# A change to a kernel

A Trainium2 kernel in Tile for eight cores. Each change is traced through the code before it is run; then its result is given, and at the end why.

## The inputs

From the reference program:

~~~python
kernel_name = 'mk_xattn_ffn_d1_seqx_r8_6848a2'
~~~

The reference program's inputs, by name, type and shape, before any split over the cores:

~~~text
x: bfloat16 [4, 256, 256]
ctx_1024: bfloat16 [4, 256, 128]
L0_xattn_in_proj_w: bfloat16 [256, 128]
L0_xattn_conv_w: bfloat16 [256, 4]
L0_xattn_conv_b: bfloat16 [256]
L0_xattn_x_proj_w: bfloat16 [40, 256]
L0_xattn_dt_proj_w: bfloat16 [256, 8]
L0_xattn_dt_proj_b: bfloat16 [256]
L0_xattn_A_log: bfloat16 [256, 16]
L0_xattn_D: bfloat16 [256]
L0_ffn_w_gate: bfloat16 [256, 8]
L0_ffn_w1: bfloat16 [8, 256, 512]
L0_ffn_w3: bfloat16 [8, 256, 512]
L0_ffn_w2: bfloat16 [8, 512, 256]
~~~

## The kernel

This version passes the check below.

~~~python
import concourse.bass as bass
import concourse.tile as tile
from concourse import mybir
from concourse.replica_groups import get_cc_xor_peer_info
F32 = mybir.dt.float32
BF16 = mybir.dt.bfloat16
ACT = mybir.ActivationFunctionType
ALU = mybir.AluOpType
GROUPS = [list(range(8))]
def input_shard_spec():
    ab = ("core_a", "core_b")
    return {
        "x": (ab, "hbm", None),
        "ctx_1024": (ab, None, None),
        "L0_xattn_dt_proj_w": ("hbm", None),
        "L0_xattn_dt_proj_b": ("hbm",),
        "L0_xattn_A_log": ("hbm", None),
        "L0_xattn_D": ("hbm",),
    }
def kernel(tc: tile.TileContext, ins: dict, outs: list) -> None:
    nc = tc.nc
    out = outs[0]
    pid = nc.vector.partition_id()
    half = nc.vector.snap(pid % 2)
    other = nc.vector.snap(1 - half)
    with (
        tc.sbuf_pool(name="const", bufs=1) as cp,
        tc.sbuf_pool(name="work", bufs=2) as wp,
        tc.psum_pool(name="pbig", bufs=2) as pbig,
        tc.psum_pool(name="py", bufs=1) as py,
        tc.psum_pool(name="pt", bufs=3) as pt,
    ):
        def big(name):
            return pbig.tile([128, 2, 512], F32, name=name, tag="big")
        def small(shape, dtype, name):
            return pt.tile(shape, dtype, name=name, tag="small")
        ctx_sb = cp.tile([128, 2, 128], BF16, name="ctx_sb")
        win_sb = cp.tile([128, 2, 128], BF16, name="win_sb")
        cw_sb = cp.tile([128, 2, 4], BF16, name="cw_sb")
        cb_sb = cp.tile([128, 2], BF16, name="cb_sb")
        xpw_sb = cp.tile([40, 256], BF16, name="xpw_sb")
        dtw_sb = cp.tile([128, 8], BF16, name="dtw_sb")
        dtb_sb = cp.tile([128, 1], BF16, name="dtb_sb")
        alog_sb = cp.tile([128, 16], BF16, name="alog_sb")
        d_sb = cp.tile([128, 1], BF16, name="d_sb")
        x_sb = cp.tile([128, 256], BF16, name="x_sb")
        wg_sb = cp.tile([128, 2, 8], BF16, name="wg_sb")
        w1_sb = cp.tile([128, 8, 2, 512], BF16, name="w1_sb")
        w3_sb = cp.tile([128, 8, 2, 512], BF16, name="w3_sb")
        w2_sb = cp.tile([128, 8, 4, 256], BF16, name="w2_sb")
        nc.sync.dma_start(out=ctx_sb[:], in_=ins["ctx_1024"][0].rearrange("(c p) d -> p c d", p=128))
        nc.scalar.dma_start(out=win_sb[:], in_=ins["L0_xattn_in_proj_w"].rearrange("(c p) d -> p c d", p=128))
        nc.gpsimd.dma_start(out=cw_sb[:], in_=ins["L0_xattn_conv_w"].rearrange("(c p) k -> p c k", p=128))
        nc.sync.dma_start(out=xpw_sb[:], in_=ins["L0_xattn_x_proj_w"][:])
        nc.scalar.dma_start(out=dtw_sb[:], in_=ins["L0_xattn_dt_proj_w"][:])
        nc.gpsimd.dma_start(out=cb_sb[:], in_=ins["L0_xattn_conv_b"].rearrange("(c p) -> p c", p=128))
        nc.sync.dma_start(out=x_sb[:], in_=ins["x"][0])
        nc.gpsimd.dma_start(out=dtb_sb[:], in_=ins["L0_xattn_dt_proj_b"].rearrange("(p o) -> p o", o=1))
        nc.gpsimd.dma_start(out=alog_sb[:], in_=ins["L0_xattn_A_log"][:])
        nc.gpsimd.dma_start(out=d_sb[:], in_=ins["L0_xattn_D"].rearrange("(p o) -> p o", o=1))
        nc.gpsimd.dma_start(out=wg_sb[:], in_=ins["L0_ffn_w_gate"].rearrange("(k p) e -> p k e", p=128))
        for e in range(8):
            nc.sync.dma_start(out=w1_sb[:, e], in_=ins["L0_ffn_w1"][e].rearrange("(k p) i -> p k i", p=128))
            nc.sync.dma_start(out=w3_sb[:, e], in_=ins["L0_ffn_w3"][e].rearrange("(k p) i -> p k i", p=128))
            nc.sync.dma_start(out=w2_sb[:, e], in_=ins["L0_ffn_w2"][e].rearrange("(k p) i -> p k i", p=128))
        ident = cp.tile([128, 128], BF16, name="ident")
        nc.gpsimd.memset(ident[:], 0.0)
        nc.gpsimd.affine_select(out=ident[:], in_=ident[:], compare_op=ALU.not_equal, fill=1.0, base=0,
                                pattern=[[-1, 128]], channel_multiplier=1)
        slide = cp.tile([128, 248], BF16, name="slide")
        nc.vector.memset(slide[:], 0.0)
        with nc.allow_low_precision(reason="0/1 selector"):
            nc.vector.tensor_reduce(out=slide[:, 120:128], in_=ident[:].rearrange("p (n k) -> p k n", k=8),
                                    axis=mybir.AxisListType.X, op=ALU.add)
        gsel = cp.tile([128, 16], BF16, name="gsel")
        with nc.allow_low_precision(reason="0/1 selector"):
            nc.vector.tensor_reduce(out=gsel[:], in_=ident[:].rearrange("p (g k) -> p g k", k=8),
                                    axis=mybir.AxisListType.X, op=ALU.add)
        mhalf = cp.tile([128, 1], F32, name="mhalf")
        nc.vector.memset(mhalf[:], -0.5)
        hT = cp.tile([128, 260], BF16, name="hT")
        nc.vector.memset(hT[:, 0:4], 0.0)
        dA_bufs = []
        for i in range(3):
            t = cp.tile([128, 2, 256], F32, name=f"dA{i}")
            nc.gpsimd.memset(t[:], 0.0)
            dA_bufs.append(t)
        recv_x = cp.tile([128, 128], BF16, name="recv_x")
        recv_o = cp.tile([128, 7, 256], BF16, name="recv_o")
        nc.gpsimd.memset(recv_o[:], 0.0)
        st0 = cp.tile([128, 6], F32, name="st0")
        mv0 = cp.tile([128, 2], F32, name="mv0")
        nc.vector.bn_stats(out=st0[:], in_=x_sb[:])
        nc.vector.bn_aggr(out=mv0[:], in_=st0[:])
        ve0 = cp.tile([128, 1], F32, name="ve0")
        rs0 = cp.tile([128, 1], F32, name="rs0")
        nb0 = cp.tile([128, 1], F32, name="nb0")
        nc.vector.tensor_scalar(out=ve0[:], in0=mv0[:, 1:2], scalar1=1e-5, scalar2=None, op0=ALU.add)
        nc.gpsimd.tensor_tensor(out=rs0[:], in0=ve0[:], in1=mhalf[:], op=ALU.pow)
        nc.vector.tensor_scalar(out=nb0[:], in0=mv0[:, 0:1], scalar1=rs0[:], scalar2=-1.0, op0=ALU.mult, op1=ALU.mult)
        sz = cp.tile([128, 256], BF16, name="sz")
        hT_ps = small([128, 256], BF16, "hT_ps")
        for c in range(2):
            nc.tensor.transpose(hT_ps[:, c * 128:(c + 1) * 128], ctx_sb[:, c, :], ident[:])
        nc.vector.tensor_copy(hT[:, 3:259], hT_ps[:])
        wk = cp.tile([128, 2, 4, 128], BF16, name="wk")
        wk_ps = big("wk_ps")
        for c in range(2):
            dg = wp.tile([128, 4, 128], BF16, name="dg")
            nc.vector.tensor_tensor(out=dg[:], in0=ident[:].unsqueeze(1).to_broadcast([128, 4, 128]),
                                    in1=cw_sb[:, c, :].unsqueeze(2).to_broadcast([128, 4, 128]), op=ALU.mult)
            nc.tensor.matmul(wk_ps[:, c, :], lhsT=win_sb[:, c, :], rhs=dg[:].rearrange("p k e -> p (k e)"),
                             start=True, stop=True)
        nc.scalar.copy(wk[:, 0].rearrange("p k e -> p (k e)"), wk_ps[:, 0, :])
        nc.vector.tensor_copy(wk[:, 1].rearrange("p k e -> p (k e)"), wk_ps[:, 1, :])
        xc_ps = big("xc_ps")
        u = cp.tile([128, 2, 256], BF16, name="u")
        for c in range(2):
            for k in range(4):
                nc.tensor.matmul(xc_ps[:, c, 0:256], lhsT=wk[:, c, k, :], rhs=hT[:, k:k + 256],
                                 start=(k == 0), stop=(k == 3))
            nc.scalar.activation(u[:, c, :], xc_ps[:, c, 0:256], ACT.Silu, bias=cb_sb[:, c:c + 1])
        nc.scalar.activation(sz[:], x_sb[:], ACT.Silu, bias=nb0[:], scale=rs0[:])
        tp_ps = small([128, 512], BF16, "tp_ps")
        for c in range(2):
            nc.tensor.transpose(tp_ps[:, c * 40:(c + 1) * 40], xpw_sb[:, c * 128:(c + 1) * 128], ident[0:40, 0:40])
        nc.tensor.transpose(tp_ps[0:8, 128:256], dtw_sb[:], ident[:])
        xpT = cp.tile([128, 2, 40], BF16, name="xpT")
        dtT = cp.tile([8, 128], BF16, name="dtT")
        nc.vector.tensor_copy(xpT[:].rearrange("p c k -> p (c k)"), tp_ps[:, 0:80])
        nc.vector.tensor_copy(dtT[:], tp_ps[0:8, 128:256])
        m_ps = small([128, 2, 128], F32, "m_ps")
        for c in range(2):
            nc.tensor.matmul(m_ps[:, c, :], lhsT=xpw_sb[0:8, c * 128:(c + 1) * 128], rhs=dtT[:], start=True, stop=True)
        m_sb = cp.tile([128, 2, 128], BF16, name="m_sb")
        nc.vector.tensor_copy(m_sb[:], m_ps[:])
        bw = cp.tile([128, 2, 2, 128], BF16, name="bw")
        for c in range(2):
            nc.vector.tensor_copy(
                bw[:, c].rearrange("p t (n k) -> p (t n) k", k=8),
                xpT[:, c, 8:40].unsqueeze(2).to_broadcast([128, 32, 8]))
        am = cp.tile([128, 16, 8], BF16, name="am")
        e8m = cp.tile([128, 8], BF16, name="e8m")
        nc.vector.tensor_copy(e8m[:], slide[:, 120:128])
        nc.vector.tensor_tensor(out=am[:], in0=alog_sb[:].unsqueeze(2).to_broadcast([128, 16, 8]),
                                in1=e8m[:].unsqueeze(1).to_broadcast([128, 16, 8]), op=ALU.mult)
        a_ps = small([128, 16], F32, "a_ps")
        nc.tensor.matmul(a_ps[:], lhsT=am[:].rearrange("p n k -> p (n k)"), rhs=gsel[:], start=True, stop=True)
        arep = cp.tile([128, 16], F32, name="arep")
        nc.scalar.activation(arep[:], a_ps[:], ACT.Exp)
        nc.vector.tensor_scalar(out=arep[:], in0=arep[:], scalar1=-1.0, scalar2=None, op0=ALU.mult)
        dd = cp.tile([128, 128], BF16, name="dd")
        nc.vector.tensor_tensor(out=dd[:], in0=ident[:], in1=d_sb[:].to_broadcast([128, 128]), op=ALU.mult)
        sel = cp.tile([128, 16, 16, 8], BF16, name="sel")
        nc.gpsimd.tensor_copy(sel[:], ident[:].rearrange("p (g k) -> p g k", k=8).unsqueeze(2).to_broadcast([128, 16, 16, 8]))
        v_ps = small([128, 256], F32, "v_ps")
        for c in range(2):
            nc.tensor.matmul(v_ps[:], lhsT=m_sb[:, c, :], rhs=u[:, c, :], start=(c == 0), stop=(c == 1))
        sp1 = cp.tile([128, 256], F32, name="sp1")
        nc.vector.tensor_scalar(out=sp1[:], in0=v_ps[:], scalar1=dtb_sb[:], scalar2=30.0, op0=ALU.add, op1=ALU.min)
        nc.scalar.activation(sp1[:], sp1[:], ACT.Exp)
        nc.scalar.activation(sp1[:], sp1[:], ACT.Ln, bias=1.0)
        uo = cp.tile([128, 256], BF16, name="uo")
        nc.vector.tensor_copy(uo[:], u[:, bass.ds(half, 1), :])
        dd2 = cp.tile([128, 2, 256], BF16, name="dd2")
        nc.vector.scalar_tensor_tensor(out=dd2[:, 0, :], in0=v_ps[:], scalar=dtb_sb[:], in1=sp1[:], op0=ALU.add, op1=ALU.max)
        nc.vector.tensor_tensor(out=dd2[:, 1, :], in0=dd2[:, 0, :], in1=uo[:], op=ALU.mult)
        bc_ps = small([128, 2, 256], F32, "bc_ps")
        for t in range(2):
            for c in range(2):
                nc.tensor.matmul(bc_ps[:, t, :], lhsT=bw[:, c, t, :], rhs=u[:, c, :], start=(c == 0), stop=(c == 1))
        bc = cp.tile([128, 2, 256], BF16, name="bc")
        nc.scalar.copy(bc[:], bc_ps[:])
        y_ps = py.tile([128, 256], F32, name="y_ps")
        nc.tensor.matmul(y_ps[:], lhsT=dd[:], rhs=uo[:], start=True, stop=False)
        for q in range(8):
            rep = big("rep")
            dA = dA_bufs[q % 3]
            for i in range(2):
                g = 2 * q + i
                nc.tensor.matmul(rep[:, i, :], lhsT=sel[:, g].rearrange("p n k -> p (n k)"),
                                 rhs=dd2[:].rearrange("p t l -> p (t l)"), start=True, stop=True)
            for i in range(2):
                g = 2 * q + i
                nc.scalar.activation(dA[:, i, 1:256], rep[:, i, 1:256], ACT.Exp, scale=arep[:, g:g + 1])
            b_t = wp.tile([128, 2, 256], BF16, name="b_t", bufs=3)
            du = wp.tile([128, 2, 256], BF16, name="du", bufs=3)
            nc.scalar.copy(du[:], rep[:, :, 256:512])
            nc.gpsimd.tensor_tensor(out=b_t[:], in0=du[:],
                                    in1=bc[:, 0, :].unsqueeze(1).to_broadcast([128, 2, 256]), op=ALU.mult)
            s = wp.tile([128, 2, 256], BF16, name="s", bufs=3)
            nc.vector.tensor_tensor_scan(out=s[:].rearrange("p g l -> p (g l)"), data0=dA[:].rearrange("p g l -> p (g l)"),
                                         data1=b_t[:].rearrange("p g l -> p (g l)"), initial=0.0, op0=ALU.mult, op1=ALU.add)
            cs = wp.tile([128, 2, 256], BF16, name="cs", bufs=3)
            nc.vector.tensor_tensor(out=cs[:], in0=s[:], in1=bc[:, 1, :].unsqueeze(1).to_broadcast([128, 2, 256]), op=ALU.mult)
            for i in range(2):
                g = 2 * q + i
                nc.tensor.matmul(y_ps[:], lhsT=slide[:, 120 - 8 * g:248 - 8 * g], rhs=cs[:, i, :],
                                 start=False, stop=(g == 15))
        g_own = cp.tile([128, 128], BF16, name="g_own")
        g_oth = cp.tile([128, 128], BF16, name="g_oth")
        nc.vector.tensor_tensor(out=g_oth[:], in0=y_ps[:, bass.ds(other * 128, 128)], in1=sz[:, bass.ds(other * 128, 128)], op=ALU.mult)
        nc.vector.tensor_tensor(out=g_own[:], in0=y_ps[:, bass.ds(half * 128, 128)], in1=sz[:, bass.ds(half * 128, 128)], op=ALU.mult)
        res = cp.tile([128, 256], BF16, name="res")
        with tc.collective(replica_groups=GROUPS, shared_outs=[recv_x[:], recv_o[:]], sems=2) as cc:
            sx, so = cc.sems
            for arm in tc.SwitchCoreId([mybir.EngineType.Pool], n=128):
                peer = get_cc_xor_peer_info(arm.logical, 1)
                cc.remote_dma(recv_x[:], g_oth[:], remote_sem=sx, pid=peer.peer_pid, routing_id=peer.peer_routing_id, dma_engine_mask=peer.peer_dma_mask)
                cc.wait_inc(sx, bin(peer.peer_dma_mask).count("1"), acquire=[recv_x[:]])
            x2 = cp.tile([128, 256], F32, name="x2")
            tr_ps = small([128, 2, 128], BF16, "tr_ps")
            nc.tensor.transpose(tr_ps[:, 0, :], g_own[:], ident[:])
            nc.tensor.transpose(tr_ps[:, 1, :], recv_x[:], ident[:])
            nc.vector.tensor_tensor(out=x2[:, bass.ds(half * 128, 128)], in0=tr_ps[:, 0, :], in1=x_sb[:, bass.ds(half * 128, 128)], op=ALU.add)
            nc.vector.tensor_tensor(out=x2[:, bass.ds(other * 128, 128)], in0=tr_ps[:, 1, :], in1=x_sb[:, bass.ds(other * 128, 128)], op=ALU.add)
            st1 = cp.tile([128, 6], F32, name="st1")
            mv1 = cp.tile([128, 2], F32, name="mv1")
            ve1 = cp.tile([128, 1], F32, name="ve1")
            rs1 = cp.tile([128, 1], F32, name="rs1")
            nc.vector.bn_stats(out=st1[:], in_=x2[:])
            nc.vector.bn_aggr(out=mv1[:], in_=st1[:])
            nc.vector.tensor_scalar(out=ve1[:], in0=mv1[:, 1:2], scalar1=1e-5, scalar2=None, op0=ALU.add)
            nc.gpsimd.tensor_tensor(out=rs1[:], in0=ve1[:], in1=mhalf[:], op=ALU.pow)
            xn = cp.tile([128, 256], BF16, name="xn")
            nc.vector.tensor_scalar(out=xn[:], in0=x2[:], scalar1=mv1[:, 0:1], scalar2=rs1[:], op0=ALU.subtract, op1=ALU.mult)
            xt_ps = small([128, 2, 128], BF16, "xt_ps")
            for k in range(2):
                nc.tensor.transpose(xt_ps[:, k, :], xn[:, k * 128:(k + 1) * 128], ident[:])
            xT = cp.tile([128, 2, 128], BF16, name="xT")
            nc.vector.tensor_copy(xT[:], xt_ps[:])
            lg_ps = small([128, 8], F32, "lg_ps")
            for k in range(2):
                nc.tensor.matmul(lg_ps[:], lhsT=xT[:, k, :], rhs=wg_sb[:, k, :], start=(k == 0), stop=(k == 1))
            th = cp.tile([128, 8], F32, name="th")
            nc.scalar.activation(th[:], lg_ps[:], ACT.Tanh, scale=1.0 / 30.0)
            m8 = cp.tile([128, 8], F32, name="m8")
            nc.vector.max(out=m8[:], in_=th[:])
            nm = cp.tile([128, 1], F32, name="nm")
            nc.vector.tensor_scalar(out=nm[:], in0=m8[:, 0:1], scalar1=-15.0, scalar2=None, op0=ALU.mult)
            t2 = cp.tile([128, 8], F32, name="t2")
            nc.scalar.activation(t2[:], th[:], ACT.Tanh, scale=15.0, bias=nm[:])
            den = cp.tile([128, 8], F32, name="den")
            nc.vector.tensor_scalar(out=den[:], in0=t2[:], scalar1=-1.0, scalar2=1.0, op0=ALU.mult, op1=ALU.add)
            nc.vector.reciprocal(out=den[:], in_=den[:])
            pr = cp.tile([128, 8], F32, name="pr")
            psum_ = cp.tile([128, 1], F32, name="psum_")
            nc.vector.scalar_tensor_tensor(out=pr[:], in0=t2[:], scalar=1.0, in1=den[:], op0=ALU.add, op1=ALU.mult, accum_out=psum_[:])
            rp = cp.tile([128, 1], F32, name="rp")
            nc.vector.reciprocal(out=rp[:], in_=psum_[:])
            mk = cp.tile([128, 8], F32, name="mk")
            nc.vector.tensor_scalar(out=mk[:], in0=th[:], scalar1=m8[:, 1:2], scalar2=rp[:], op0=ALU.is_ge, op1=ALU.mult)
            wt = cp.tile([128, 8], F32, name="wt")
            nc.vector.tensor_tensor(out=wt[:], in0=mk[:], in1=pr[:], op=ALU.mult)
            acc = x2
            for e in range(8):
                ab = big("ab")
                for j in range(4):
                    for k in range(2):
                        nc.tensor.matmul(ab[:, 0, j * 128:(j + 1) * 128], lhsT=w1_sb[:, e, k, j * 128:(j + 1) * 128],
                                         rhs=xT[:, k, :], start=(k == 0), stop=(k == 1))
                for j in range(4):
                    for k in range(2):
                        nc.tensor.matmul(ab[:, 1, j * 128:(j + 1) * 128], lhsT=w3_sb[:, e, k, j * 128:(j + 1) * 128],
                                         rhs=xT[:, k, :], start=(k == 0), stop=(k == 1))
                sa = wp.tile([128, 512], BF16, name="sa")
                nc.scalar.activation(sa[:], ab[:, 0, :], ACT.Silu)
                hh = wp.tile([128, 4, 128], BF16, name="hh")
                nc.vector.tensor_tensor(out=hh[:].rearrange("p j t -> p (j t)"), in0=ab[:, 1, :], in1=sa[:], op=ALU.mult)
                o_ps = small([128, 256], F32, "o_ps")
                for j in range(4):
                    nc.tensor.matmul(o_ps[:], lhsT=hh[:, j, :], rhs=w2_sb[:, e, j, :], start=(j == 0), stop=(j == 3))
                dst = res if e == 7 else wp.tile([128, 256], F32, name="acc")
                nc.vector.scalar_tensor_tensor(out=dst[:], in0=o_ps[:], scalar=wt[:, e:e + 1], in1=acc[:], op0=ALU.mult, op1=ALU.add)
                acc = dst
            for arm in tc.SwitchCoreId([mybir.EngineType.Pool], n=128):
                r = arm.logical % 8
                base = arm.logical - r
                if r:
                    to = get_cc_xor_peer_info(arm.logical, r)
                    cc.remote_dma(recv_o[:, r - 1, :], res[:], remote_sem=so, pid=to.peer_pid, routing_id=to.peer_routing_id, dma_engine_mask=to.peer_dma_mask)
                else:
                    total = sum(bin(get_cc_xor_peer_info(base + i, i).peer_dma_mask).count("1") for i in range(1, 8))
                    cc.wait_inc(so, total, acquire=[recv_o[:]])
        ov = out.rearrange("b (h p) d -> p (b h) d", p=128)
        nc.scalar.dma_start(out=ov[:, 0, :], in_=res[:])
        nc.sync.dma_start(out=ov[:, 1:8, :], in_=recv_o[:])
~~~

## The check

Each version is built for the chip and then run in the instruction-level simulator with its race detector on. The run must end, and the outputs must be finite and agree with the reference within bounds. A version can fail by a data race, a semaphore race, a deadlock, NaN or inf, wrong values, a read of memory that it has not written, or a refusal by the build. The simulator fills memory that was never written with NaN and refuses most reads of bytes that still belong to an earlier tile. Tile gives a tile its slot at its first write; tiles of one tag take their slots in the order in which the code first writes them, while other ready work may be reordered; a deadlock over slots is found when the kernel is built.

## Change 1, to the kernel above

~~~diff
--- before.py
+++ after.py
@@ -17,186 +17,205 @@
         "L0_xattn_A_log": ("hbm", None),
         "L0_xattn_D": ("hbm",),
     }
+BDVE = (0,)
+CPOOL = (2, 4)
 def kernel(tc: tile.TileContext, ins: dict, outs: list) -> None:
     nc = tc.nc
-    out = outs[0]
-    pid = nc.vector.partition_id()
-    half = nc.vector.snap(pid % 2)
-    other = nc.vector.snap(1 - half)
+    eng = mybir.EngineType
     with (
         tc.sbuf_pool(name="const", bufs=1) as cp,
-        tc.sbuf_pool(name="work", bufs=2) as wp,
-        tc.psum_pool(name="pbig", bufs=2) as pbig,
-        tc.psum_pool(name="py", bufs=1) as py,
-        tc.psum_pool(name="pt", bufs=3) as pt,
+        tc.sbuf_pool(name="work", bufs=4) as wp,
+        tc.manual_schedule(engines={eng.PE, eng.Activation, eng.DVE, eng.Pool, eng.SP}),
     ):
+        _body(tc, nc, ins, outs[0], cp, wp)
+def _body(tc, nc, ins, out, cp, wp):
+    ctx_sb = cp.tile([128, 2, 128], BF16, name="ctx_sb")
+    win_sb = cp.tile([128, 2, 128], BF16, name="win_sb")
+    cw_sb = cp.tile([128, 2, 4], BF16, name="cw_sb")
+    cb_sb = cp.tile([128, 2], BF16, name="cb_sb")
+    xpw_sb = cp.tile([40, 256], BF16, name="xpw_sb")
+    dtw_sb = cp.tile([128, 8], BF16, name="dtw_sb")
+    dtb_sb = cp.tile([128, 1], BF16, name="dtb_sb")
+    alog_sb = cp.tile([128, 16], BF16, name="alog_sb")
+    d_sb = cp.tile([128, 1], BF16, name="d_sb")
+    x_sb = cp.tile([128, 256], BF16, name="x_sb")
+    wg_sb = cp.tile([128, 2, 8], BF16, name="wg_sb")
+    w1_sb = cp.tile([128, 8, 2, 512], BF16, name="w1_sb")
+    w3_sb = cp.tile([128, 8, 2, 512], BF16, name="w3_sb")
+    w2_sb = cp.tile([128, 8, 4, 256], BF16, name="w2_sb")
+    nc.sync.dma_start(out=cw_sb[:], in_=ins["L0_xattn_conv_w"].rearrange("(c p) k -> p c k", p=128))
+    nc.sync.dma_start(out=ctx_sb[:], in_=ins["ctx_1024"][0].rearrange("(c p) d -> p c d", p=128))
+    nc.sync.dma_start(out=win_sb[:], in_=ins["L0_xattn_in_proj_w"].rearrange("(c p) d -> p c d", p=128))
+    nc.sync.dma_start(out=xpw_sb[:], in_=ins["L0_xattn_x_proj_w"][:])
+    nc.sync.dma_start(out=dtw_sb[:], in_=ins["L0_xattn_dt_proj_w"][:])
+    nc.sync.dma_start(out=x_sb[:], in_=ins["x"][0])
+    nc.sync.dma_start(out=cb_sb[:], in_=ins["L0_xattn_conv_b"].rearrange("(c p) -> p c", p=128))
+    ident = cp.tile([128, 128], BF16, name="ident")
+    nc.gpsimd.memset(ident[:], 0.0)
+    nc.gpsimd.affine_select(out=ident[:], in_=ident[:], compare_op=ALU.not_equal, fill=1.0, base=0,
+                            pattern=[[-1, 128]], channel_multiplier=1)
+    nc.gpsimd.dma_start(out=alog_sb[:], in_=ins["L0_xattn_A_log"][:])
+    nc.gpsimd.dma_start(out=dtb_sb[:], in_=ins["L0_xattn_dt_proj_b"].rearrange("(p o) -> p o", o=1))
+    nc.gpsimd.dma_start(out=d_sb[:], in_=ins["L0_xattn_D"].rearrange("(p o) -> p o", o=1))
+    nc.gpsimd.dma_start(out=wg_sb[:], in_=ins["L0_ffn_w_gate"].rearrange("(k p) e -> p k e", p=128))
+    for e in range(8):
+        nc.sync.dma_start(out=w1_sb[:, e], in_=ins["L0_ffn_w1"][e].rearrange("(k p) i -> p k i", p=128))
+        nc.sync.dma_start(out=w3_sb[:, e], in_=ins["L0_ffn_w3"][e].rearrange("(k p) i -> p k i", p=128))
+        nc.sync.dma_start(out=w2_sb[:, e], in_=ins["L0_ffn_w2"][e].rearrange("(k p) i -> p k i", p=128))
+    slide = cp.tile([128, 248], BF16, name="slide")
+    nc.vector.memset(slide[:], 0.0)
+    mhalf = cp.tile([128, 1], F32, name="mhalf")
+    nc.vector.memset(mhalf[:], -0.5)
+    hT = cp.tile([128, 260], BF16, name="hT")
+    nc.vector.memset(hT[:, 0:4], 0.0)
+    dA_bufs = []
+    for i in range(4):
+        t = cp.tile([128, 2, 256], F32, name=f"dA{i}")
+        nc.vector.memset(t[:, :, 0:1], 0.0)
+        dA_bufs.append(t)
+    gsel = cp.tile([128, 16], BF16, name="gsel")
+    e8m = cp.tile([128, 8], BF16, name="e8m")
+    cwf = cp.tile([128, 2, 4], F32, name="cwf")
+    recv_x = cp.tile([128, 128], BF16, name="recv_x")
+    recv_o = cp.tile([128, 7, 256], BF16, name="recv_o")
+    sel = cp.tile([128, 16, 16, 8], BF16, name="sel")
+    nc.gpsimd.tensor_scalar(out=sel[:], in0=ident[:].rearrange("p (g k) -> p g k", k=8).unsqueeze(2).to_broadcast([128, 16, 16, 8]),
+                            scalar1=-1.0, scalar2=None, op0=ALU.mult)
+    st0 = cp.tile([128, 6], F32, name="st0")
+    mv0 = cp.tile([128, 2], F32, name="mv0")
+    rs0 = cp.tile([128, 1], F32, name="rs0")
+    nb0 = cp.tile([128, 1], F32, name="nb0")
+    sz = cp.tile([128, 256], BF16, name="sz")
+    wk = cp.tile([128, 2, 4, 128], BF16, name="wk")
+    dg = cp.tile([128, 2, 4, 128], BF16, name="dg")
+    u = cp.tile([128, 2, 256], BF16, name="u")
+    uo = cp.tile([128, 256], BF16, name="uo")
+    xpT = cp.tile([128, 2, 40], BF16, name="xpT")
+    dtT = cp.tile([8, 128], BF16, name="dtT")
+    m_sb = cp.tile([128, 2, 128], BF16, name="m_sb")
+    bw = cp.tile([128, 2, 2, 128], BF16, name="bw")
+    am = cp.tile([128, 16, 8], BF16, name="am")
+    arep = cp.tile([128, 16], F32, name="arep")
+    dd = cp.tile([128, 128], BF16, name="dd")
+    dd2 = cp.tile([128, 2, 256], BF16, name="dd2")
+    bc = cp.tile([128, 2, 256], BF16, name="bc")
+    with tc.psum_pool(name="pro", bufs=1) as pp:
+        hT_ps = pp.tile([128, 2, 128], BF16, name="hT_ps")
+        wk_ps = pp.tile([128, 2, 512], F32, name="wk_ps")
+        xc_ps = pp.tile([128, 2, 256], F32, name="xc_ps")
+        tp_ps = pp.tile([128, 256], BF16, name="tp_ps")
+        ma_ps = pp.tile([128, 272], F32, name="ma_ps")
+        v_ps = pp.tile([128, 256], F32, name="v_ps")
+        bc_ps = pp.tile([128, 2, 256], F32, name="bc_ps")
+        nc.vector.tensor_copy(cwf[:], cw_sb[:])
+        for c in range(2):
+            for k in range(4):
+                nc.vector.tensor_scalar(out=dg[:, c, k, :], in0=ident[:], scalar1=cwf[:, c, k:k + 1], scalar2=None, op0=ALU.mult)
+            nc.tensor.matmul(wk_ps[:, c, :], lhsT=win_sb[:, c, :], rhs=dg[:, c].rearrange("p k e -> p (k e)"), start=True, stop=True)
+        for c in range(2):
+            nc.tensor.transpose(hT_ps[:, c, :], ctx_sb[:, c, :], ident[:])
+        nc.vector.tensor_copy(hT[:, 3:259], hT_ps[:].rearrange("p c l -> p (c l)"))
+        nc.scalar.copy(wk[:, 0].rearrange("p k e -> p (k e)"), wk_ps[:, 0, :])
+        nc.scalar.copy(wk[:, 1].rearrange("p k e -> p (k e)"), wk_ps[:, 1, :])
+        for c in range(2):
+            nc.tensor.transpose(tp_ps[:, c * 40:(c + 1) * 40], xpw_sb[:, c * 128:(c + 1) * 128], ident[0:40, 0:40])
+        nc.tensor.transpose(tp_ps[0:8, 128:256], dtw_sb[:], ident[:])
+        nc.vector.tensor_copy(dtT[:], tp_ps[0:8, 128:256])
+        nc.vector.tensor_copy(xpT[:].rearrange("p c k -> p (c k)"), tp_ps[:, 0:80])
+        def conv(c):
+            for k in range(4):
+                nc.tensor.matmul(xc_ps[:, c, :], lhsT=wk[:, c, k, :], rhs=hT[:, k:k + 256], start=(k == 0), stop=(k == 3))
+        conv(0)
+        nc.scalar.activation(u[:, 0, :], xc_ps[:, 0, :], ACT.Silu, bias=cb_sb[:, 0:1])
+        for c in range(2):
+            nc.tensor.matmul(ma_ps[:, c * 128:(c + 1) * 128], lhsT=xpw_sb[0:8, c * 128:(c + 1) * 128], rhs=dtT[:], start=True, stop=True)
+        conv(1)
+        nc.vector.bn_stats(out=st0[:], in_=x_sb[:])
+        nc.vector.bn_aggr(out=mv0[:], in_=st0[:])
+        nc.gpsimd.tensor_scalar(out=rs0[:], in0=mv0[:, 1:2], scalar1=1e-5, scalar2=-0.5, op0=ALU.add, op1=ALU.pow)
+        nc.vector.tensor_copy(m_sb[:].rearrange("p c e -> p (c e)"), ma_ps[:, 0:256])
+        nc.vector.tensor_scalar(out=nb0[:], in0=mv0[:, 0:1], scalar1=rs0[:], scalar2=-1.0, op0=ALU.mult, op1=ALU.mult)
+        nc.scalar.activation(sz[:], x_sb[:], ACT.Silu, bias=nb0[:], scale=rs0[:])
+        nc.scalar.activation(u[:, 1, :], xc_ps[:, 1, :], ACT.Silu, bias=cb_sb[:, 1:2])
+        with nc.allow_low_precision(reason="0/1 selector"):
+            nc.vector.tensor_reduce(out=slide[:, 120:128], in_=ident[:].rearrange("p (n k) -> p k n", k=8),
+                                    axis=mybir.AxisListType.X, op=ALU.add)
+            nc.vector.tensor_reduce(out=gsel[:], in_=ident[:].rearrange("p (g k) -> p g k", k=8),
+                                    axis=mybir.AxisListType.X, op=ALU.add)
+        nc.vector.tensor_copy(e8m[:], slide[:, 120:128])
+        for c in range(2):
+            nc.vector.tensor_scalar(out=bw[:, c, 0].rearrange("p (n k) -> p n k", k=8),
+                                    in0=xpT[:, c, 8:24].unsqueeze(2).to_broadcast([128, 16, 8]), scalar1=-1.0, scalar2=None, op0=ALU.mult)
+            nc.vector.tensor_copy(bw[:, c, 1].rearrange("p (n k) -> p n k", k=8),
+                                  xpT[:, c, 24:40].unsqueeze(2).to_broadcast([128, 16, 8]))
+        nc.vector.tensor_tensor(out=am[:], in0=alog_sb[:].unsqueeze(2).to_broadcast([128, 16, 8]),
+                                in1=e8m[:].unsqueeze(1).to_broadcast([128, 16, 8]), op=ALU.mult)
+        nc.vector.tensor_tensor(out=dd[:], in0=ident[:], in1=d_sb[:].to_broadcast([128, 128]), op=ALU.mult)
+        nc.tensor.matmul(ma_ps[:, 256:272], lhsT=am[:].rearrange("p n k -> p (n k)"), rhs=gsel[:], start=True, stop=True)
+        for c in range(2):
+            nc.tensor.matmul(v_ps[:], lhsT=m_sb[:, c, :], rhs=u[:, c, :], start=(c == 0), stop=(c == 1))
+        pid = nc.vector.partition_id()
+        half = nc.vector.snap(pid % 2)
+        other = nc.vector.snap(1 - half)
+        nc.vector.tensor_copy(uo[:], u[:, bass.ds(half, 1), :])
+        nc.scalar.activation(dd2[:, 0, :], v_ps[:], ACT.Softplus, bias=dtb_sb[:])
+        for t in range(2):
+            for c in range(2):
+                nc.tensor.matmul(bc_ps[:, t, :], lhsT=bw[:, c, t, :], rhs=u[:, c, :], start=(c == 0), stop=(c == 1))
+        nc.vector.tensor_copy(bc[:, 0, :], bc_ps[:, 0, :])
+        nc.vector.tensor_tensor(out=dd2[:, 1, :], in0=dd2[:, 0, :], in1=uo[:], op=ALU.mult)
+        nc.vector.tensor_copy(bc[:, 1, :], bc_ps[:, 1, :])
+        nc.scalar.activation(arep[:], ma_ps[:, 256:272], ACT.Exp)
+    nc.gpsimd.memset(recv_o[:], 0.0)
+    with tc.psum_pool(name="pbig", bufs=3) as pbig, tc.psum_pool(name="pt", bufs=2) as pt:
         def big(name):
             return pbig.tile([128, 2, 512], F32, name=name, tag="big")
         def small(shape, dtype, name):
             return pt.tile(shape, dtype, name=name, tag="small")
-        ctx_sb = cp.tile([128, 2, 128], BF16, name="ctx_sb")
-        win_sb = cp.tile([128, 2, 128], BF16, name="win_sb")
-        cw_sb = cp.tile([128, 2, 4], BF16, name="cw_sb")
-        cb_sb = cp.tile([128, 2], BF16, name="cb_sb")
-        xpw_sb = cp.tile([40, 256], BF16, name="xpw_sb")
-        dtw_sb = cp.tile([128, 8], BF16, name="dtw_sb")
-        dtb_sb = cp.tile([128, 1], BF16, name="dtb_sb")
-        alog_sb = cp.tile([128, 16], BF16, name="alog_sb")
-        d_sb = cp.tile([128, 1], BF16, name="d_sb")
-        x_sb = cp.tile([128, 256], BF16, name="x_sb")
-        wg_sb = cp.tile([128, 2, 8], BF16, name="wg_sb")
-        w1_sb = cp.tile([128, 8, 2, 512], BF16, name="w1_sb")
-        w3_sb = cp.tile([128, 8, 2, 512], BF16, name="w3_sb")
-        w2_sb = cp.tile([128, 8, 4, 256], BF16, name="w2_sb")
-        nc.sync.dma_start(out=ctx_sb[:], in_=ins["ctx_1024"][0].rearrange("(c p) d -> p c d", p=128))
-        nc.scalar.dma_start(out=win_sb[:], in_=ins["L0_xattn_in_proj_w"].rearrange("(c p) d -> p c d", p=128))
-        nc.gpsimd.dma_start(out=cw_sb[:], in_=ins["L0_xattn_conv_w"].rearrange("(c p) k -> p c k", p=128))
-        nc.sync.dma_start(out=xpw_sb[:], in_=ins["L0_xattn_x_proj_w"][:])
-        nc.scalar.dma_start(out=dtw_sb[:], in_=ins["L0_xattn_dt_proj_w"][:])
-        nc.gpsimd.dma_start(out=cb_sb[:], in_=ins["L0_xattn_conv_b"].rearrange("(c p) -> p c", p=128))
-        nc.sync.dma_start(out=x_sb[:], in_=ins["x"][0])
-        nc.gpsimd.dma_start(out=dtb_sb[:], in_=ins["L0_xattn_dt_proj_b"].rearrange("(p o) -> p o", o=1))
-        nc.gpsimd.dma_start(out=alog_sb[:], in_=ins["L0_xattn_A_log"][:])
-        nc.gpsimd.dma_start(out=d_sb[:], in_=ins["L0_xattn_D"].rearrange("(p o) -> p o", o=1))
-        nc.gpsimd.dma_start(out=wg_sb[:], in_=ins["L0_ffn_w_gate"].rearrange("(k p) e -> p k e", p=128))
-        for e in range(8):
-            nc.sync.dma_start(out=w1_sb[:, e], in_=ins["L0_ffn_w1"][e].rearrange("(k p) i -> p k i", p=128))
-            nc.sync.dma_start(out=w3_sb[:, e], in_=ins["L0_ffn_w3"][e].rearrange("(k p) i -> p k i", p=128))
-            nc.sync.dma_start(out=w2_sb[:, e], in_=ins["L0_ffn_w2"][e].rearrange("(k p) i -> p k i", p=128))
-        ident = cp.tile([128, 128], BF16, name="ident")
-        nc.gpsimd.memset(ident[:], 0.0)
-        nc.gpsimd.affine_select(out=ident[:], in_=ident[:], compare_op=ALU.not_equal, fill=1.0, base=0,
-                                pattern=[[-1, 128]], channel_multiplier=1)
-        slide = cp.tile([128, 248], BF16, name="slide")
-        nc.vector.memset(slide[:], 0.0)
-        with nc.allow_low_precision(reason="0/1 selector"):
-            nc.vector.tensor_reduce(out=slide[:, 120:128], in_=ident[:].rearrange("p (n k) -> p k n", k=8),
-                                    axis=mybir.AxisListType.X, op=ALU.add)
-        gsel = cp.tile([128, 16], BF16, name="gsel")
-        with nc.allow_low_precision(reason="0/1 selector"):
-            nc.vector.tensor_reduce(out=gsel[:], in_=ident[:].rearrange("p (g k) -> p g k", k=8),
-                                    axis=mybir.AxisListType.X, op=ALU.add)
-        mhalf = cp.tile([128, 1], F32, name="mhalf")
-        nc.vector.memset(mhalf[:], -0.5)
-        hT = cp.tile([128, 260], BF16, name="hT")
-        nc.vector.memset(hT[:, 0:4], 0.0)
-        dA_bufs = []
-        for i in range(3):
-            t = cp.tile([128, 2, 256], F32, name=f"dA{i}")
-            nc.gpsimd.memset(t[:], 0.0)
-            dA_bufs.append(t)
-        recv_x = cp.tile([128, 128], BF16, name="recv_x")
-        recv_o = cp.tile([128, 7, 256], BF16, name="recv_o")
-        nc.gpsimd.memset(recv_o[:], 0.0)
-        st0 = cp.tile([128, 6], F32, name="st0")
-        mv0 = cp.tile([128, 2], F32, name="mv0")
-        nc.vector.bn_stats(out=st0[:], in_=x_sb[:])
-        nc.vector.bn_aggr(out=mv0[:], in_=st0[:])
-        ve0 = cp.tile([128, 1], F32, name="ve0")
-        rs0 = cp.tile([128, 1], F32, name="rs0")
-        nb0 = cp.tile([128, 1], F32, name="nb0")
-        nc.vector.tensor_scalar(out=ve0[:], in0=mv0[:, 1:2], scalar1=1e-5, scalar2=None, op0=ALU.add)
-        nc.gpsimd.tensor_tensor(out=rs0[:], in0=ve0[:], in1=mhalf[:], op=ALU.pow)
-        nc.vector.tensor_scalar(out=nb0[:], in0=mv0[:, 0:1], scalar1=rs0[:], scalar2=-1.0, op0=ALU.mult, op1=ALU.mult)
-        sz = cp.tile([128, 256], BF16, name="sz")
-        hT_ps = small([128, 256], BF16, "hT_ps")
-        for c in range(2):
-            nc.tensor.transpose(hT_ps[:, c * 128:(c + 1) * 128], ctx_sb[:, c, :], ident[:])
-        nc.vector.tensor_copy(hT[:, 3:259], hT_ps[:])
-        wk = cp.tile([128, 2, 4, 128], BF16, name="wk")
-        wk_ps = big("wk_ps")
-        for c in range(2):
-            dg = wp.tile([128, 4, 128], BF16, name="dg")
-            nc.vector.tensor_tensor(out=dg[:], in0=ident[:].unsqueeze(1).to_broadcast([128, 4, 128]),
-                                    in1=cw_sb[:, c, :].unsqueeze(2).to_broadcast([128, 4, 128]), op=ALU.mult)
-            nc.tensor.matmul(wk_ps[:, c, :], lhsT=win_sb[:, c, :], rhs=dg[:].rearrange("p k e -> p (k e)"),
-                             start=True, stop=True)
-        nc.scalar.copy(wk[:, 0].rearrange("p k e -> p (k e)"), wk_ps[:, 0, :])
-        nc.vector.tensor_copy(wk[:, 1].rearrange("p k e -> p (k e)"), wk_ps[:, 1, :])
-        xc_ps = big("xc_ps")
-        u = cp.tile([128, 2, 256], BF16, name="u")
-        for c in range(2):
-            for k in range(4):
-                nc.tensor.matmul(xc_ps[:, c, 0:256], lhsT=wk[:, c, k, :], rhs=hT[:, k:k + 256],
-                                 start=(k == 0), stop=(k == 3))
-            nc.scalar.activation(u[:, c, :], xc_ps[:, c, 0:256], ACT.Silu, bias=cb_sb[:, c:c + 1])
-        nc.scalar.activation(sz[:], x_sb[:], ACT.Silu, bias=nb0[:], scale=rs0[:])
-        tp_ps = small([128, 512], BF16, "tp_ps")
-        for c in range(2):
-            nc.tensor.transpose(tp_ps[:, c * 40:(c + 1) * 40], xpw_sb[:, c * 128:(c + 1) * 128], ident[0:40, 0:40])
-        nc.tensor.transpose(tp_ps[0:8, 128:256], dtw_sb[:], ident[:])
-        xpT = cp.tile([128, 2, 40], BF16, name="xpT")
-        dtT = cp.tile([8, 128], BF16, name="dtT")
-        nc.vector.tensor_copy(xpT[:].rearrange("p c k -> p (c k)"), tp_ps[:, 0:80])
-        nc.vector.tensor_copy(dtT[:], tp_ps[0:8, 128:256])
-        m_ps = small([128, 2, 128], F32, "m_ps")
-        for c in range(2):
-            nc.tensor.matmul(m_ps[:, c, :], lhsT=xpw_sb[0:8, c * 128:(c + 1) * 128], rhs=dtT[:], start=True, stop=True)
-        m_sb = cp.tile([128, 2, 128], BF16, name="m_sb")
-        nc.vector.tensor_copy(m_sb[:], m_ps[:])
-        bw = cp.tile([128, 2, 2, 128], BF16, name="bw")
-        for c in range(2):
-            nc.vector.tensor_copy(
-                bw[:, c].rearrange("p t (n k) -> p (t n) k", k=8),
-                xpT[:, c, 8:40].unsqueeze(2).to_broadcast([128, 32, 8]))
-        am = cp.tile([128, 16, 8], BF16, name="am")
-        e8m = cp.tile([128, 8], BF16, name="e8m")
-        nc.vector.tensor_copy(e8m[:], slide[:, 120:128])
-        nc.vector.tensor_tensor(out=am[:], in0=alog_sb[:].unsqueeze(2).to_broadcast([128, 16, 8]),
-                                in1=e8m[:].unsqueeze(1).to_broadcast([128, 16, 8]), op=ALU.mult)
-        a_ps = small([128, 16], F32, "a_ps")
-        nc.tensor.matmul(a_ps[:], lhsT=am[:].rearrange("p n k -> p (n k)"), rhs=gsel[:], start=True, stop=True)
-        arep = cp.tile([128, 16], F32, name="arep")
-        nc.scalar.activation(arep[:], a_ps[:], ACT.Exp)
-        nc.vector.tensor_scalar(out=arep[:], in0=arep[:], scalar1=-1.0, scalar2=None, op0=ALU.mult)
-        dd = cp.tile([128, 128], BF16, name="dd")
-        nc.vector.tensor_tensor(out=dd[:], in0=ident[:], in1=d_sb[:].to_broadcast([128, 128]), op=ALU.mult)
-        sel = cp.tile([128, 16, 16, 8], BF16, name="sel")
-        nc.gpsimd.tensor_copy(sel[:], ident[:].rearrange("p (g k) -> p g k", k=8).unsqueeze(2).to_broadcast([128, 16, 16, 8]))
-        v_ps = small([128, 256], F32, "v_ps")
-        for c in range(2):
-            nc.tensor.matmul(v_ps[:], lhsT=m_sb[:, c, :], rhs=u[:, c, :], start=(c == 0), stop=(c == 1))
-        sp1 = cp.tile([128, 256], F32, name="sp1")
-        nc.vector.tensor_scalar(out=sp1[:], in0=v_ps[:], scalar1=dtb_sb[:], scalar2=30.0, op0=ALU.add, op1=ALU.min)
-        nc.scalar.activation(sp1[:], sp1[:], ACT.Exp)
-        nc.scalar.activation(sp1[:], sp1[:], ACT.Ln, bias=1.0)
-        uo = cp.tile([128, 256], BF16, name="uo")
-        nc.vector.tensor_copy(uo[:], u[:, bass.ds(half, 1), :])
-        dd2 = cp.tile([128, 2, 256], BF16, name="dd2")
-        nc.vector.scalar_tensor_tensor(out=dd2[:, 0, :], in0=v_ps[:], scalar=dtb_sb[:], in1=sp1[:], op0=ALU.add, op1=ALU.max)
-        nc.vector.tensor_tensor(out=dd2[:, 1, :], in0=dd2[:, 0, :], in1=uo[:], op=ALU.mult)
-        bc_ps = small([128, 2, 256], F32, "bc_ps")
-        for t in range(2):
-            for c in range(2):
-                nc.tensor.matmul(bc_ps[:, t, :], lhsT=bw[:, c, t, :], rhs=u[:, c, :], start=(c == 0), stop=(c == 1))
-        bc = cp.tile([128, 2, 256], BF16, name="bc")
-        nc.scalar.copy(bc[:], bc_ps[:])
-        y_ps = py.tile([128, 256], F32, name="y_ps")
-        nc.tensor.matmul(y_ps[:], lhsT=dd[:], rhs=uo[:], start=True, stop=False)
-        for q in range(8):
-            rep = big("rep")
-            dA = dA_bufs[q % 3]
+        y_ps = small([128, 256], F32, "y_ps")
+        reps, cs_t = {}, {}
+        def emit_rep(q):
+            rep = reps[q] = big("rep")
+            for i in range(2):
+                nc.tensor.matmul(rep[:, i, :], lhsT=sel[:, 2 * q + i].rearrange("p n k -> p (n k)"),
+                                 rhs=dd2[:].rearrange("p t l -> p (t l)"), start=True, stop=True)
+        def emit_y(q):
             for i in range(2):
                 g = 2 * q + i
-                nc.tensor.matmul(rep[:, i, :], lhsT=sel[:, g].rearrange("p n k -> p (n k)"),
-                                 rhs=dd2[:].rearrange("p t l -> p (t l)"), start=True, stop=True)
+                nc.tensor.matmul(y_ps[:], lhsT=slide[:, 120 - 8 * g:248 - 8 * g], rhs=cs_t[q][:, i, :],
+                                 start=False, stop=(g == 15))
+        def emit_cmul(q, s):
+            cs = cs_t[q] = wp.tile([128, 2, 256], BF16, name="cs")
+            e = nc.gpsimd if q in CPOOL else nc.vector
+            e.tensor_tensor(out=cs[:], in0=s[:], in1=bc[:, 1, :].unsqueeze(1).to_broadcast([128, 2, 256]), op=ALU.mult)
+        emit_rep(0)
+        nc.tensor.matmul(y_ps[:], lhsT=dd[:], rhs=uo[:], start=True, stop=False)
+        emit_rep(1)
+        emit_rep(2)
+        prev = None
+        for q in range(8):
+            rep = reps[q]
+            dA = dA_bufs[q % 4]
+            du = wp.tile([128, 2, 256], BF16, name="du")
+            if q == 0:
+                nc.scalar.copy(du[:], rep[:, :, 256:512])
             for i in range(2):
                 g = 2 * q + i
                 nc.scalar.activation(dA[:, i, 1:256], rep[:, i, 1:256], ACT.Exp, scale=arep[:, g:g + 1])
-            b_t = wp.tile([128, 2, 256], BF16, name="b_t", bufs=3)
-            du = wp.tile([128, 2, 256], BF16, name="du", bufs=3)
-            nc.scalar.copy(du[:], rep[:, :, 256:512])
-            nc.gpsimd.tensor_tensor(out=b_t[:], in0=du[:],
-                                    in1=bc[:, 0, :].unsqueeze(1).to_broadcast([128, 2, 256]), op=ALU.mult)
-            s = wp.tile([128, 2, 256], BF16, name="s", bufs=3)
+            if q:
+                nc.scalar.copy(du[:], rep[:, :, 256:512])
+            b_t = wp.tile([128, 2, 256], BF16, name="b_t")
+            (nc.vector if q in BDVE else nc.gpsimd).tensor_tensor(
+                out=b_t[:], in0=du[:], in1=bc[:, 0, :].unsqueeze(1).to_broadcast([128, 2, 256]), op=ALU.mult)
+            s = wp.tile([128, 2, 256], BF16, name="s")
             nc.vector.tensor_tensor_scan(out=s[:].rearrange("p g l -> p (g l)"), data0=dA[:].rearrange("p g l -> p (g l)"),
                                          data1=b_t[:].rearrange("p g l -> p (g l)"), initial=0.0, op0=ALU.mult, op1=ALU.add)
-            cs = wp.tile([128, 2, 256], BF16, name="cs", bufs=3)
-            nc.vector.tensor_tensor(out=cs[:], in0=s[:], in1=bc[:, 1, :].unsqueeze(1).to_broadcast([128, 2, 256]), op=ALU.mult)
-            for i in range(2):
-                g = 2 * q + i
-                nc.tensor.matmul(y_ps[:], lhsT=slide[:, 120 - 8 * g:248 - 8 * g], rhs=cs[:, i, :],
-                                 start=False, stop=(g == 15))
+            emit_cmul(q, s)
+            if q >= 1:
+                emit_y(q - 1)
+            if q + 3 < 8:
+                emit_rep(q + 3)
+        emit_y(7)
         g_own = cp.tile([128, 128], BF16, name="g_own")
         g_oth = cp.tile([128, 128], BF16, name="g_oth")
         nc.vector.tensor_tensor(out=g_oth[:], in0=y_ps[:, bass.ds(other * 128, 128)], in1=sz[:, bass.ds(other * 128, 128)], op=ALU.mult)
@@ -209,31 +228,59 @@
                 cc.remote_dma(recv_x[:], g_oth[:], remote_sem=sx, pid=peer.peer_pid, routing_id=peer.peer_routing_id, dma_engine_mask=peer.peer_dma_mask)
                 cc.wait_inc(sx, bin(peer.peer_dma_mask).count("1"), acquire=[recv_x[:]])
             x2 = cp.tile([128, 256], F32, name="x2")
+            st1 = cp.tile([128, 2, 6], F32, name="st1")
+            mv1 = cp.tile([128, 2], F32, name="mv1")
+            rs1 = cp.tile([128, 1], F32, name="rs1")
             tr_ps = small([128, 2, 128], BF16, "tr_ps")
+            def warm(n):
+                for _ in range(n):
+                    nc.tensor.matmul(tr_w[:, 0, 0:256], lhsT=ident[:], rhs=w1_sb[:, 0, 0, 0:256], start=True, stop=True)
+            tr_w = big("warm")
+            warm(3)
             nc.tensor.transpose(tr_ps[:, 0, :], g_own[:], ident[:])
+            nc.vector.tensor_tensor(out=x2[:, bass.ds(half * 128, 128)], in0=tr_ps[:, 0, :], in1=x_sb[:, bass.ds(half * 128, 128)], op=ALU.add)
+            nc.vector.bn_stats(out=st1[:, 0, :], in_=x2[:, bass.ds(half * 128, 128)])
+            warm(6)
             nc.tensor.transpose(tr_ps[:, 1, :], recv_x[:], ident[:])
-            nc.vector.tensor_tensor(out=x2[:, bass.ds(half * 128, 128)], in0=tr_ps[:, 0, :], in1=x_sb[:, bass.ds(half * 128, 128)], op=ALU.add)
             nc.vector.tensor_tensor(out=x2[:, bass.ds(other * 128, 128)], in0=tr_ps[:, 1, :], in1=x_sb[:, bass.ds(other * 128, 128)], op=ALU.add)
-            st1 = cp.tile([128, 6], F32, name="st1")
-            mv1 = cp.tile([128, 2], F32, name="mv1")
-            ve1 = cp.tile([128, 1], F32, name="ve1")
-            rs1 = cp.tile([128, 1], F32, name="rs1")
-            nc.vector.bn_stats(out=st1[:], in_=x2[:])
+            nc.vector.bn_stats(out=st1[:, 1, :], in_=x2[:, bass.ds(other * 128, 128)])
             nc.vector.bn_aggr(out=mv1[:], in_=st1[:])
-            nc.vector.tensor_scalar(out=ve1[:], in0=mv1[:, 1:2], scalar1=1e-5, scalar2=None, op0=ALU.add)
-            nc.gpsimd.tensor_tensor(out=rs1[:], in0=ve1[:], in1=mhalf[:], op=ALU.pow)
+            nc.gpsimd.tensor_scalar(out=rs1[:], in0=mv1[:, 1:2], scalar1=1e-5, scalar2=-0.5, op0=ALU.add, op1=ALU.pow)
             xn = cp.tile([128, 256], BF16, name="xn")
             nc.vector.tensor_scalar(out=xn[:], in0=x2[:], scalar1=mv1[:, 0:1], scalar2=rs1[:], op0=ALU.subtract, op1=ALU.mult)
+            warm(8)
             xt_ps = small([128, 2, 128], BF16, "xt_ps")
             for k in range(2):
                 nc.tensor.transpose(xt_ps[:, k, :], xn[:, k * 128:(k + 1) * 128], ident[:])
             xT = cp.tile([128, 2, 128], BF16, name="xT")
             nc.vector.tensor_copy(xT[:], xt_ps[:])
+            ab_t, hh_t = {}, {}
+            def up(e):
+                ab = ab_t[e] = big("ab")
+                for t, w in ((0, w1_sb), (1, w3_sb)):
+                    for j in range(4):
+                        for k in range(2):
+                            nc.tensor.matmul(ab[:, t, j * 128:(j + 1) * 128], lhsT=w[:, e, k, j * 128:(j + 1) * 128],
+                                             rhs=xT[:, k, :], start=(k == 0), stop=(k == 1))
+            def act(e):
+                ab = ab_t[e]
+                sa = wp.tile([128, 512], BF16, name="sa")
+                nc.scalar.activation(sa[:], ab[:, 0, :], ACT.Silu)
+                hh = hh_t[e] = wp.tile([128, 4, 128], BF16, name="hh")
+                nc.vector.tensor_tensor(out=hh[:].rearrange("p j t -> p (j t)"), in0=ab[:, 1, :], in1=sa[:], op=ALU.mult)
+            def down(e, acc):
+                o_ps = small([128, 256], F32, "o_ps")
+                for j in range(4):
+                    nc.tensor.matmul(o_ps[:], lhsT=hh_t[e][:, j, :], rhs=w2_sb[:, e, j, :], start=(j == 0), stop=(j == 3))
+                dst = res if e == 7 else wp.tile([128, 256], F32, name="acc")
+                nc.vector.scalar_tensor_tensor(out=dst[:], in0=o_ps[:], scalar=wt[:, e:e + 1], in1=acc[:], op0=ALU.mult, op1=ALU.add)
+                return dst
             lg_ps = small([128, 8], F32, "lg_ps")
             for k in range(2):
                 nc.tensor.matmul(lg_ps[:], lhsT=xT[:, k, :], rhs=wg_sb[:, k, :], start=(k == 0), stop=(k == 1))
             th = cp.tile([128, 8], F32, name="th")
             nc.scalar.activation(th[:], lg_ps[:], ACT.Tanh, scale=1.0 / 30.0)
+            up(0)
             m8 = cp.tile([128, 8], F32, name="m8")
             nc.vector.max(out=m8[:], in_=th[:])
             nm = cp.tile([128, 1], F32, name="nm")
@@ -252,27 +299,17 @@
             nc.vector.tensor_scalar(out=mk[:], in0=th[:], scalar1=m8[:, 1:2], scalar2=rp[:], op0=ALU.is_ge, op1=ALU.mult)
             wt = cp.tile([128, 8], F32, name="wt")
             nc.vector.tensor_tensor(out=wt[:], in0=mk[:], in1=pr[:], op=ALU.mult)
+            act(0)
+            up(1)
+            act(1)
+            up(2)
             acc = x2
             for e in range(8):
-                ab = big("ab")
-                for j in range(4):
-                    for k in range(2):
-                        nc.tensor.matmul(ab[:, 0, j * 128:(j + 1) * 128], lhsT=w1_sb[:, e, k, j * 128:(j + 1) * 128],
-                                         rhs=xT[:, k, :], start=(k == 0), stop=(k == 1))
-                for j in range(4):
-                    for k in range(2):
-                        nc.tensor.matmul(ab[:, 1, j * 128:(j + 1) * 128], lhsT=w3_sb[:, e, k, j * 128:(j + 1) * 128],
-                                         rhs=xT[:, k, :], start=(k == 0), stop=(k == 1))
-                sa = wp.tile([128, 512], BF16, name="sa")
-                nc.scalar.activation(sa[:], ab[:, 0, :], ACT.Silu)
-                hh = wp.tile([128, 4, 128], BF16, name="hh")
-                nc.vector.tensor_tensor(out=hh[:].rearrange("p j t -> p (j t)"), in0=ab[:, 1, :], in1=sa[:], op=ALU.mult)
-                o_ps = small([128, 256], F32, "o_ps")
-                for j in range(4):
-                    nc.tensor.matmul(o_ps[:], lhsT=hh[:, j, :], rhs=w2_sb[:, e, j, :], start=(j == 0), stop=(j == 3))
-                dst = res if e == 7 else wp.tile([128, 256], F32, name="acc")
-                nc.vector.scalar_tensor_tensor(out=dst[:], in0=o_ps[:], scalar=wt[:, e:e + 1], in1=acc[:], op0=ALU.mult, op1=ALU.add)
-                acc = dst
+                if e + 2 < 8:
+                    act(e + 2)
+                acc = down(e, acc)
+                if e + 3 < 8:
+                    up(e + 3)
             for arm in tc.SwitchCoreId([mybir.EngineType.Pool], n=128):
                 r = arm.logical % 8
                 base = arm.logical - r
~~~

### Trace

**Step 1. Hunks in order.**
- Header: `BDVE = (0,)` and `CPOOL = (2, 4)` are added. The kernel opens `tc.manual_schedule` over five engines, pool `work` goes to 4 bufs, and the body moves to `_body`.
- Loads: mostly on `nc.sync`, reordered. The fills of `dA` shrink to column 0, and there are four `dA` buffers.
- Prologue: new PSUM pool `pro` (7 tiles). `sel` and the B half of `bw` are negated, `arep` is not. Softplus replaces Exp/Ln/max. `rs0` is one Pool instruction. The core id is read later.
- Scan loop: pools `pbig` (3) and `pt` (2). `rep` runs three ahead and `emit_y` one behind; some products move between DVE and Pool.
- Exchange: `warm` matmuls, `st1` as `[128, 2, 6]`, `rs1` in one Pool instruction.
- Experts: `up`, `act`, `down` pipelined.

**Step 2. Do the signs still cancel?** `sel` holds -1 on the selector, so `rep` is -(delta) and -(delta·u). `arep` is now +exp(A_log), so `Exp(scale=arep·rep)` = exp(-delta·exp(A_log)), as before. `du` is -(delta·u). `bw[:, c, 0]` takes `xpT[:, c, 8:24]` times -1, so `bc[:, 0]` is -B and `b_t` is +delta·u·B. `bw[:, c, 1]` takes 24:40 unnegated, so C keeps its sign. The old 32-wide copy gave t=0 rows 8..23 and t=1 rows 24..39: the same split. The D term uses `dd` and `uo`, neither negated. Negation in bf16 is exact. The algebra agrees.

**Step 3. PSUM space.** In `pro`: `hT_ps` 1 bank, `wk_ps` 4096 B so 2, `xc_ps` 2048 B so 1, `tp_ps` 1, `ma_ps` 1088 B so 1, `v_ps` 1, `bc_ps` 2048 B so 1. That is 8 of 8. After its `with` closes, `pbig` takes 3×2 = 6 and `pt` 2: 8 again. The last reader of `pro` in code, `arep` from `ma_ps[:, 256:272]`, stands before the close. The second pools reuse banks, and Tile must order `emit_rep(0)` after those readers; this is its release mechanism, whose lines are not printed.

**Step 4. Do groups in a shared bank clear each other?** `conv(0)` and `conv(1)` share the `xc_ps` bank. The Trainium skill's PSUM page says the first flagged matmul clears written bits over the whole bank but leaves data. `conv(0)` has stopped before `conv(1)` starts, so only bits of finished sums go. `ma_ps` has three single-matmul groups, and `bc_ps` runs t=0 to its end before t=1. `y_ps` stays open from `dd` to g=15 alone in its bank, while `rep` matmuls go to other tiles. Could ACT reading `xc_ps[:, 0]` collide with `conv(1)`, or DVE reading `ma_ps[:, 0:256]` with the write at 256:272? Same tile and bank, so Tile serializes them at bank level.

**Step 5. Slots of `big` with issue order fixed.** Reps 0, 1, 2 take slots 0, 1, 2. At q=0 ACT reads rep 0 (copy and two Exps), then `emit_rep(3)` takes slot 0. At q=4, `emit_rep(7)` takes rep 4's slot after its reads. `warm` is the ninth tile and takes rep 5's slot, its last use being `warm(8)`. `up(0)` takes rep 6's, `up(1)` rep 7's, `up(2)` the warm slot after `warm(8)`. At e=0 `up(3)` takes ab 0's, read by `act(0)`. At e=4 `up(7)` takes ab 4's, read by `act(4)` at e=2. Every release precedes the claim in code, so no wait points forward.

**Step 6. Slots of `small` and `work`.** `y_ps` 0, `tr_ps` 1, `xt_ps` 0 after `g_own` and `g_oth`, `lg_ps` 1 after both x2 adds, then `o_ps` alternates, each read by its own `down`. In `work`, `cs` q is read in `emit_y(q)` one trip later; four slots suffice. `hh` is at most three live. `acc` is read one `down` later. No cycle appears here either. Pool's sequence is also forward: `rs0` needs `mv0`, emitted earlier; `rs1` stands after the peer wait, and its operand needs that peer data anyway.

**Step 7. Is anything read unwritten?** The scan reads all 512 columns of `dA`: columns 1..255 come from Exp and column 0 from `memset(t[:, :, 0:1])` on each of four buffers. `hT` is read up to column 258; 0..3 are zeroed and 3..258 copied. `dg` is written by eight `tensor_scalar`s before the matmuls. `cwf` is copied from `cw_sb`. `slide` is filled before `e8m` copies it. `recv_o` is zeroed by Pool before the collective names it. `x2` is split by `half` and `other`, each half written before its `bn_stats`. `tr_w` is never read. `tr_w` and `wt` are closure names bound before the first call.

**Step 8. Rotating `dA` four ways.** At q=4, ACT rewrites `dA0`; the scan at q=0 reads it earlier in code. Tile's dependency holds that write. No loss.

**Step 9. Operand legality.** The Pool products read `du`, `s`, `bc`, all SBUF, so the ban on Pool in PSUM is kept. `rs0` and `rs1` on Pool use `add` then `pow` with immediates; the passing code ran `pow` on Pool as `tensor_tensor`. The Trainium skill does not say whether `tensor_scalar` takes it. `sel` has three free dims in `tensor_scalar`, the pattern of the previous Pool copy. `bn_aggr` gets `[128, 2, 6]`: two records of equal count 128, which aggregate to the 256-wide mean and variance. Reductions stay under `allow_low_precision`.

**Step 10. Softplus.** `dd2[:, 0]` = Softplus(v + dtb), the function that min, Exp, Ln and max approximated. The bias `dtb_sb` is `[128, 1]` bf16, a form the Silu bias `cb_sb` already uses. Whether the enum has a table in the simulator is not shown; the ScalarE page's function list is open-ended. This is the main unknown for a refusal.

**Step 11. Collective.** `recv_x` and `recv_o` are still the shared outs, `sx` and `so` are still separate, and the masks and totals match the previous ones. PE's transpose of `recv_x` follows the `acquire` in `wait_inc`; the `warm` matmuls before it touch only `ident`, `w1_sb` and `tr_w`. No semaphore has changed its waiters.

**Step 12. Weighing.** No fault was found in signs, slots, banks, or first writes. The riskiest new access is the first `rep` write into banks that `pro` held; the close of the `pro` block after `arep`, with Tile's release dependency, covers it. Softplus and Pool `tensor_scalar` with `pow` remain as small risks of a refusal. The forecast is a pass.

Verdict before the run: it passes the check (chance of passing: 77 in 100).

### Result

The version was refused by the build.

~~~text
AssertionError: tensor_scalar on nc.gpsimd: op0=add and op1=pow must each be one of bypass, add, subtract, mult, max, min, is_equal, is_gt, is_ge, is_le, is_lt, the Pool engine's TENSOR_SCALAR op set (neuron-cc: NCC_IXCG966 "Instruction engine check failed (Pool)"; a bit-vector op pair is a Vector-engine-only form there, NCC_IBIR766). not_equal and the bit-vector ops run on nc.vector.tensor_scalar; divide, pow, mod and abs_max on neither engine's tensor_scalar
~~~

## Trying a fix

The message refuses a `tensor_scalar` on `nc.gpsimd` with `op0=add` and `op1=pow`: `pow` is absent from the op set listed for Pool, and `tensor_scalar` takes it on neither engine. Two printed lines have that pair, the ones that write `rs0` and `rs1`; the `rs0` line is built first. Change 1 folded the DVE add and the Pool `tensor_tensor` power into one Pool instruction, the form that step 9 left open. A repair has to supply (variance + 1e-5) to the power -0.5 by legal forms. Moving the pair to DVE would be refused too. A Pool `tensor_scalar` add followed by the `tensor_tensor` power against `mhalf`, which is still filled with -0.5, is legal and keeps the whole step on Pool, as the change wanted. Both lines need it.

~~~diff
--- before.py
+++ after.py
@@ -133,5 +133,6 @@
         nc.vector.bn_stats(out=st0[:], in_=x_sb[:])
         nc.vector.bn_aggr(out=mv0[:], in_=st0[:])
-        nc.gpsimd.tensor_scalar(out=rs0[:], in0=mv0[:, 1:2], scalar1=1e-5, scalar2=-0.5, op0=ALU.add, op1=ALU.pow)
+        nc.gpsimd.tensor_scalar(out=rs0[:], in0=mv0[:, 1:2], scalar1=1e-5, scalar2=None, op0=ALU.add)
+        nc.gpsimd.tensor_tensor(out=rs0[:], in0=rs0[:], in1=mhalf[:], op=ALU.pow)
         nc.vector.tensor_copy(m_sb[:].rearrange("p c e -> p (c e)"), ma_ps[:, 0:256])
         nc.vector.tensor_scalar(out=nb0[:], in0=mv0[:, 0:1], scalar1=rs0[:], scalar2=-1.0, op0=ALU.mult, op1=ALU.mult)
@@ -246,5 +247,6 @@
             nc.vector.bn_stats(out=st1[:, 1, :], in_=x2[:, bass.ds(other * 128, 128)])
             nc.vector.bn_aggr(out=mv1[:], in_=st1[:])
-            nc.gpsimd.tensor_scalar(out=rs1[:], in0=mv1[:, 1:2], scalar1=1e-5, scalar2=-0.5, op0=ALU.add, op1=ALU.pow)
+            nc.gpsimd.tensor_scalar(out=rs1[:], in0=mv1[:, 1:2], scalar1=1e-5, scalar2=None, op0=ALU.add)
+            nc.gpsimd.tensor_tensor(out=rs1[:], in0=rs1[:], in1=mhalf[:], op=ALU.pow)
             xn = cp.tile([128, 256], BF16, name="xn")
             nc.vector.tensor_scalar(out=xn[:], in0=x2[:], scalar1=mv1[:, 0:1], scalar2=rs1[:], op0=ALU.subtract, op1=ALU.mult)
~~~

Both Pool `tensor_scalar` calls now use only `add`, and the power has the form that the passing kernel ran. Each power reads and writes the same `[128, 1]` elements in place, so Tile orders it after the add, and no space is added. What the first refusal hid is the larger risk: everything built after `rs0`, above all `ACT.Softplus`, and the reuse of the `pro` banks. A pass is likelier than not. Chance of passing: 73 in 100.

The patched version passed the check.

The run confirms that the refusal is gone and that nothing behind it fails the check, `ACT.Softplus` included; the patched version was not run on a chip. The patch cures the fault at both sites where the pair stood. It gives up the single instruction for each sum and power, while both stay on Pool as the change intended. No run tested either hunk alone.

## Why change 1 failed

The rule that decides the case comes from the message: in a `tensor_scalar` on `nc.gpsimd`, each of the two operators has to be in that instruction's own set. Before the change both sites met it, because the only operator in their `tensor_scalar` was an add on `nc.vector`, and the power ran as a Pool `tensor_tensor` against `mhalf`.

On a chip. The build refuses this version, so no program exists and nothing reaches a chip.

The trace in hindsight. Step 9 went wrong. It reached the deciding instructions, saw that the passing code ran `pow` on Pool "as `tensor_tensor`", and left open whether `tensor_scalar` takes it; step 12 then reduced that to a small risk. An operator accepted in `tensor_tensor` was treated as mild support for the same operator in `tensor_scalar`, a different instruction with its own set. The printed code held a warning: at each of the two sites the old lines spent two instructions, an extra tile and the constant `mhalf` on a sum and a power, and the diff left `mhalf` without a reader. The set itself is printed only in the message.

Step 10 called Softplus "the main unknown for a refusal"; the patched version keeps it and passes, so it was no fault. In step 6, that `rs1` "stands after the peer wait" is true of the code's order but orders nothing: this `wait_inc` holds no engine. The order comes from the operand, which the same sentence names, through `recv_x`, `tr_ps`, `x2`, `st1` and `mv1`. The conclusion stands. Step 7 miscounts `dg`: four `tensor_scalar`s, not eight, stand before the first matmul on it, and the other four stand before the second. Each matmul reads only its own half, so nothing unwritten is read.

To carry over. When a change writes a `tensor_scalar` on Pool, whether by folding two instructions into one or otherwise, check both `op0` and `op1` against that instruction's own operator set; that `tensor_tensor` takes `pow` there says nothing for `tensor_scalar`, where the message excludes it on both engines.
